# A change to a kernel

A Trainium2 kernel in raw Bass. Each change is traced through the code before it is run; then its result is given, and at the end why.

## The inputs

The reference program's inputs, by name, type and shape:

~~~text
x: float32 [16, 56, 256]
ctx_1024: float32 [16, 1500, 128]
mask_BxS2_bf1: bool [16, 1500]
L0_xattn_Wq: float32 [256, 2048]
L0_xattn_Wk: float32 [128, 1024]
L0_xattn_Wv: float32 [128, 1024]
L0_xattn_Wo: float32 [2048, 256]
L0_ffn_factors: float32 [8, 256, 256]
L0_ffn_bias: float32 [256]
L1_xattn_Wq: float32 [256, 2048]
L1_xattn_Wk: float32 [128, 2048]
L1_xattn_Wv: float32 [128, 2048]
L1_xattn_Wo: float32 [2048, 256]
L1_xattn_gq: float32 [128]
L1_xattn_gk: float32 [128]
L1_ffn_w_router: float32 [256, 16]
L1_ffn_we1: float32 [16, 256, 128]
L1_ffn_we3: float32 [16, 256, 128]
L1_ffn_we2: float32 [16, 128, 256]
L1_ffn_ws1: float32 [256, 512]
L1_ffn_ws3: float32 [256, 512]
L1_ffn_ws2: float32 [512, 256]
~~~

## The kernel

This version passes the check below. Parts that the changes do not touch are left out, as marked.

~~~python
from collections import namedtuple
from contextlib import ExitStack
import concourse.bass as bass
# ... lines 4 to 9 stand in the diff
AX = mybir.AxisListType
B, QS, D = 16, 56, 256
S, C = 1500, 128
H, HD, G0 = 16, 128, 8
KT, NT = 125, 12
QW, HALF = H * QS, H * QS // 2
TT, NTT = 112, 8
KC = D // 128
RANK, E, HS = 8, 16, 512
NEXP = E + HS // 128
# ... lines 20 to 26 stand in the diff
NG = 4
DVE_G = 3
STEPS = ["MMMMMA"] * 3 + ["MMMNNA"] * 3 + ["NNNNNA"] * 2 + ["TNNNNNA"] + ["NNNNNA"] * 3
SIDE = "".join(STEPS)
NSIDE = len(SIDE)
STEP_AT = [sum(len(x) for x in STEPS[:t]) for t in range(NT + 1)]
SIDE_V = sum(x != "A" for x in SIDE)
SIDE_A = SIDE.count("A")
assert (SIDE.count("M"), SIDE.count("N"), SIDE_A) == (QBLK * NMC, NT * DVE_G, NT) and NSIDE % 2 == 1
def need(eng, sem, value):
    if isinstance(value, int) and value <= 0:
        return
    eng.wait_ge(sem, value)
def side_number(k):
    return SIDE[:k].count(SIDE[k])
def side_done(s, batch, k):
    if SIDE[k] == "A":
        return s.side_act, SIDE_A * batch + SIDE[:k + 1].count("A")
    return s.side_dve, SIDE_V * batch + sum(x != "A" for x in SIDE[:k + 1])
def layer_norm_vector(dve, m, s):
# ... lines 47 to 52 left out
    dve.tensor_scalar(m.vareps[:, :], m.meanvar[:, :, 1], LN_EPS, None, ALU.add).then_inc(s.ln_var, 1)
    dve.wait_ge(s.ln_std, 1)
    dve.reciprocal(m.rstd[:, :], m.std[:, :]).then_inc(s.ln_rstd, 1)
    dve.wait_ge(s.ln_rstd, 1)
    for j in range(NTT):
        dve.tensor_scalar(m.xn[:, j, :], m.x[:, j, :], m.meanvar[:, j, 0:1], m.rstd[:, j:j + 1],
                          ALU.subtract, ALU.mult).then_inc(s.xn, 1)
# ... lines 60 to 63 left out
def semaphores(sem, tag, names):
    return namedtuple("Semaphores", names)(*[sem(f"{tag}_{n}") for n in names])
class Buffers:
    pass
class Banks:
    def __init__(self, jobs, sems, count=8):
        self.jobs, self.sems, self.count = jobs, sems, count
    def number(self, n):
        return sum(j[0] == self.jobs[n][0] for j in self.jobs[:n + 1])
    def wait_free(self, pe, n):
        if n >= self.count:
            pe.wait_ge(self.sems[self.jobs[n - self.count][0]], self.number(n - self.count))
def before_attention(nc, m, a, tag, sem):
    s = semaphores(sem, tag, LN_SEMAPHORES + ["ld_x", "ld_mask", "ld_const", "ld_w0", "ld_w1", "const", "ready", "on_act", "on_dve", "xnT",
                 "fold", "w_hi", "g_hi", "mcount"])
    jobs = [("act", "fold", i) for i in range(8)]
# ... lines 80 to 84 left out
    with ExitStack() as ctx:
        sb = lambda n, sh, dt: ctx.enter_context(nc.sbuf_tensor(f"{tag}_{n}", sh, dt))
# ... lines 87 to 97 left out
        def _(sp):
            sp.dma_start(wqT[:, :, :], a.wqT0).then_inc(s.ld_w0, 16)
            sp.dma_start(wkT0[:, :, :], a.wkT0).then_inc(s.ld_w0, 16)
            sp.dma_start(m.x[:, :, :], a.x).then_inc(s.ld_x, 16)
            sp.dma_start(wkT1[:, :, :], a.wkT1).then_inc(s.ld_w1, 16)
            sp.dma_start(wk1[:, :], a.wk1).then_inc(s.ld_w1, 16)
# ... lines 104 to 109 stand in the diff
            act.wait_ge(s.ld_w1, 32)
            act.activation(m.norm_hi[:, DVE_G * 512:], wk1[:, :], ACT.Copy).then_inc(s.w_hi, 1)
            for n, (who, kind, i) in enumerate(jobs):
                bank = bk[n % 8]
                if kind == "fold":
                    act.wait_ge(s.ready, n + 1)
                    act.activation(fold[:, 2 * i:2 * i + 2, :, :], bank[:, :], ACT.Copy, scale=SCALE).then_inc(s.on_act, 1)
                elif kind == "gram":
                    act.wait_ge(s.ready, n + 1)
                    act.activation(m.norm_hi[:, 512 * i:512 * i + 512], bank[:, :], ACT.Copy).then_inc(s.g_hi, 1)
                elif kind == "turn":
                    act.wait_ge(s.ready, n + 1)
                    act.activation(m.xnT[:, i // 2, HALF * (i % 2):HALF * (i % 2) + HALF], bank[:, 0:HALF],
                                   ACT.Copy).then_inc(s.on_act, 1)
                elif who == "act":
                    act.wait_ge(s.ready, n + 1)
                    h, half = i // 2, i % 2
                    act.activation(m.qs[:, 8 * half:8 * half + 8, h, :],
                                   bank[:, 0:HALF].rearrange("p (b q) -> p b q", q=QS), ACT.Copy).then_inc(s.on_act, 1)
        @block.vector
        def _(dve):
            dve.memset(m.ones[:, :], 1.0).then_inc(s.const, 1)
            dve.memset(m.ones8[:, :].bitcast(F32), 1.0).then_inc(s.const, 1)
            dve.memset(m.eps[:, :], RMS_EPS).then_inc(s.const, 1)
            dve.wait_ge(s.ld_x, 16)
            layer_norm_vector(dve, m, s)
            dve.wait_ge(s.ld_mask, 16)
            dve.tensor_scalar(m.mask_bias[:, :, :], masku[:, :, :], MASKED, -MASKED, ALU.mult, ALU.add).then_inc(s.const, 1)
            dve.tensor_copy(maskf[:, :, :], masku[:, :, :]).then_inc(s.mcount, 1)
            dve.wait_ge(s.mcount, 1)
            dve.tensor_reduce(msum[:, :], maskf[:, :, :], AX.X, ALU.add).then_inc(s.mcount, 1)
# ... lines 141 to 143 left out
            for n, (who, kind, i) in enumerate(jobs):
# ... lines 145 to 148 left out
                if kind == "gram":
                    dve.wait_ge(s.g_hi, i + 1)
                    cols = slice(512 * i, 512 * i + 512)
                    dve.tensor_tensor(m.norm_lo[:, cols], bank[:, :], m.norm_hi[:, cols].bitcast(F32),
                                      ALU.subtract).then_inc(s.on_dve, 1)
                elif kind == "valid":
                    dve.tensor_scalar(m.valid[:, :], bank[:, 0:B], 1.0, None, ALU.min).then_inc(s.on_dve, 1)
                else:
                    h, half = i // 2, i % 2
                    dve.tensor_copy(m.qs[:, 8 * half:8 * half + 8, h, :],
                                    bank[:, 0:HALF].rearrange("p (b q) -> p b q", q=QS)).then_inc(s.on_dve, 1)
        @block.tensor
        def _(pe):
            for n, (who, kind, i) in enumerate(jobs):
# ... lines 163 to 176 left out
                        last = pe.matmul(bank[:, 128 * c:128 * c + 128], wkT1[:, h, :], wkT1[:, h, :],
                                         start=True, stop=True)
                elif kind == "valid":
                    pe.wait_ge(s.mcount, 2)
                    pe.wait_ge(s.const, 1)
# ... lines 182 to 188 stand in the diff
                        last = pe.transpose(bank[:, TT * c:TT * c + TT], m.xn[:, j, 128 * (i // 2):128 * (i // 2) + 128],
                                            m.ident[0:TT, 0:TT])
                else:
                    if i == 0:
                        pe.wait_ge(s.on_act, 12)
                    h, half = i // 2, i % 2
                    for kc in range(KC):
                        last = pe.matmul(bank[:, 0:HALF], fold[:, h, kc, :], m.xnT[:, kc, HALF * half:HALF * half + HALF],
# ... lines 197 to 225 stand in the diff
            msq = sb("msq", [KT, NT, 12], F32)
            msqa = sb("msqa", [KT, NT, 4], F32)
# ... lines 228 to 238 stand in the diff
            with eng.Fori(1, B // 2 - 1) as i:
                body(2 * i, 0, True, True)
# ... lines 241 to 256 stand in the diff
            def body(b, par, nxt, nxt2):
                if nxt:
                    load_nat(b + 1, 1 - par)
                if nxt2:
                    load_land(b + 2)
                    if first:
# ... lines 263 to 272 left out
        def _(act):
            def high_parts(b, par):
                act.wait_ge(s.ld_land, 16 * (b + 1))
                need(act, s.scores, NT * (b - 1))
                act.activation(chi[par][:, :], land[:, :], ACT.Copy).then_inc(s.ctx_hi, 1)
# ... lines 278 to 286 stand in the diff
                if t == 0:
                    need(act, s.rk_pre, 2 * b)
                bank = side[(k + par) % 2]
                for c in range(4):
                    sq = bank[0:KT, 128 * c:128 * c + 128]
                    last = act.activation(sq, sq, ACT.Square, accum_out=msqa[:, t, c:c + 1])
                last.then_inc(s.side_act, 1)
            def exp(b, par, t):
                if first:
                    act.wait_ge(s.scores, NT * b + t + 1)
                    src = slots[0:KT, slot_of(par, t), :, 0:HALF]
# ... lines 298 to 311 stand in the diff
                if first:
                    act.activation(dst, psO[:, :, 0:HALF], ACT.Copy, scale=m.valid[:, bass.ds(b, 1)]).then_inc(s.o_raw, 1)
                else:
# ... lines 315 to 353 stand in the diff
                    q, v = side_done(s, b - 1, SIDE.rindex("M"))
# ... lines 355 to 377 stand in the diff
                mask_row(1)
            batches(pool, body)
        @block.vector
        def _(dve):
            def max_chunk(b, par, k):
                i = side_number(k)
                j, c = i // NMC, i % NMC
                dve.wait_ge(s.side_pe, NSIDE * b + k + 1)
                if i == 0:
                    dve.wait_ge(s.mask_row, b + 1)
                    need(dve, s.negmax, b)
                bank = side[(k + par) % 2][0:TT, 0:MC]
                dve.sem_inc(s.dve_passed, 1)
                dve.tensor_tensor_reduce(bank, bank, mrow[:, MC * c:MC * c + MC], 1.0, -3.0e38, ALU.add, ALU.max,
                                         mx[:, j, c:c + 1]).then_inc(s.side_dve, 1)
                if i == QBLK * NMC - 1:
                    q, v = side_done(s, b, k)
                    dve.wait_ge(q, v)
                    dve.tensor_reduce(negmax[:, :], mx[:, :, :], AX.X, ALU.max, negate=True).then_inc(s.negmax, 1)
            def spread_shift(b, par, k):
                dve.wait_ge(s.side_pe, NSIDE * b + k + 1)
                need(dve, s.scores, NT * (b - 1))
                src = side[(k + par) % 2][0:QBLK, 0:TT].unsqueeze(1).to_broadcast([QBLK, QBLK, TT])
                dve.tensor_tensor(shift[par][:, :].rearrange("p (j c) -> p j c", c=TT), src,
                                  m.diag[:, :].rearrange("p (j c) -> p j c", c=TT), ALU.mult).then_inc(s.side_dve, 1)
            def norms(b, par, k):
# ... lines 404 to 412 stand in the diff
                dve.wait_ge(s.side_pe, NSIDE * b + k + 1)
# ... lines 414 to 420 stand in the diff
                {"M": max_chunk, "N": norms, "T": spread_shift}[SIDE[k]](b, par, k)
            def norms_out(b):
                dve.wait_ge(s.side_dve, SIDE_V * (b + 1))
                dve.wait_ge(s.side_act, SIDE_A * (b + 1))
                dst = m.rk[:, bass.ds(b, 1), :, :].rearrange("p o t h -> p (o t) h")
                dve.tensor_scalar(dst[:, :, 0:12], msq[:, :, :], 1.0 / HD, RMS_EPS, ALU.mult, ALU.add).then_inc(s.rk_pre, 1)
                dve.tensor_scalar(dst[:, :, 12:16], msqa[:, :, :], 1.0 / HD, RMS_EPS, ALU.mult, ALU.add).then_inc(s.rk_pre, 1)
            def scale_scores(b, par, t):
                dve.wait_ge(s.scores, NT * b + t + 1)
                need(dve, s.probs, NT * b + t - 1)
                src = slots[0:KT, slot_of(par, t), :, 0:HALF].rearrange("p a (h q) -> p a h q", q=QS)
# ... lines 432 to 509 stand in the diff
                if k == 0:
                    pe.wait_ge(s.ctx_hi, b + 1)
                    pe.wait_ge(s.q_hi, b + 1)
                if k >= 2:
                    pe.wait_ge(*side_done(s, b, k - 2))
                elif not (isinstance(b, int) and b == 0):
                    pe.wait_ge(*side_done(s, b - 1, k - 2 + NSIDE))
                if kind == "M":
                    j, c = i // NMC, i % NMC
                    last = pe.matmul(bank[0:TT, 0:MC], qhi[par][:, TT * j:TT * j + TT], chi[par][:, MC * c:MC * c + MC],
                                     start=True, stop=True)
                elif kind == "T":
                    pe.wait_ge(s.negmax, b + 1)
                    last = pe.transpose(bank[0:QBLK, 0:TT], negmax[:, :], m.ident[0:TT, 0:TT])
                else:
                    t, g = (i // DVE_G, i % DVE_G) if kind == "N" else (i, DVE_G)
                    keys, cols = slice(KT * t, KT * t + KT), slice(512 * g, 512 * g + 512)
                    if kind == "A":
                        if t == 0:
                            pe.wait_ge(s.ctx_lo, b + 1)
                        pe.matmul(bank[0:KT, :], clo[par][:, keys], m.norm_hi[:, cols], start=True, stop=False)
                    pe.matmul(bank[0:KT, :], chi[par][:, keys], m.norm_lo[:, cols], start=kind == "N", stop=False)
# ... lines 532 to 558 stand in the diff
    jobs += [("dve", "out", i) for i in range(4)]
    jobs += [("act", "turn", i) for i in range(4)]
    jobs += [("dve", "ffn", j) for j in range(NTT)]
    jobs += [("act", "turn2", i) for i in range(4)]
    banks = Banks(jobs, {"act": s.on_act, "dve": s.on_dve})
    with ExitStack() as ctx:
        sb = lambda n, sh, dt: ctx.enter_context(nc.sbuf_tensor(f"{tag}_{n}", sh, dt))
# ... lines 566 to 570 left out
        fac = sb("fac", [128, KC, RANK, D], F32)
# ... lines 572 to 577 left out
        sq = [sb(f"sq{i}", [HD, HALF], F32) for i in range(2)]
        std = [sb(f"std{i}", [HD, HALF], F32) for i in range(2)]
        qn = [sb(f"qn{i}", [HD, HALF], F32) for i in range(2)]
        block = ctx.enter_context(nc.Block())
        NQ = 2 * H
        first_q = len(jobs)
# ... lines 584 to 589 stand in the diff
            sp.dma_start(wq[:, :, :], a.wq1).then_inc(s.ld_wq, 16)
            sp.dma_start(wkT[:, :, :], a.wkT1).then_inc(s.ld_wk, 16)
            sp.dma_start(gains[:, :], a.gains).then_inc(s.ld_g, 16)
        @block.scalar
        def _(act):
            for n, (who, kind, i) in enumerate(jobs):
# ... lines 596 to 603 left out
                act.wait_ge(s.ready, n + 1)
                if kind == "vo":
                    act.activation(vo[:, 2 * i:2 * i + 2, :], bank[:, :], ACT.Copy).then_inc(s.on_act, 1)
                elif kind == "outT":
                    act.activation(yT[:, i // 2, HALF * (i % 2):HALF * (i % 2) + HALF], bank[:, 0:HALF],
                                   ACT.Copy).then_inc(s.on_act, 1)
                else:
                    act.activation(m.xnT[:, i // 2, HALF * (i % 2):HALF * (i % 2) + HALF], bank[:, 0:HALF],
                                   ACT.Copy).then_inc(s.on_act, 1)
            for n in range(NQ + 3):
                if n < NQ:
                    act.wait_ge(s.q, n + 1)
                    need(act, s.ms, n - 1)
                    act.activation(sq[n % 2][:, :], bk[n % 4][:, 0:HALF], ACT.Square).then_inc(s.sq, 1)
                if 1 <= n <= NQ:
                    act.wait_ge(s.ms, n)
                    need(act, s.rinv, n - 2)
                    act.activation(std[(n - 1) % 2][:, :], bk[4 + (n - 1) % 2][:, 0:HALF], ACT.Sqrt, bias=m.eps[:, 0:1],
                                   scale=1.0 / HD).then_inc(s.std, 1)
                if n >= 3:
                    k = n - 3
                    act.wait_ge(s.qf, k + 1)
                    act.activation(m.qs[:, 8 * (k % 2):8 * (k % 2) + 8, k // 2, :],
# ... lines 627 to 632 stand in the diff
            dve.tensor_scalar(gain[:, :], gains[:, 0:1], gains[:, 1:2], SCALE, ALU.mult, ALU.mult).then_inc(s.gain, 1)
            for n, (who, kind, i) in enumerate(jobs):
                bank = bk[n % 8]
                if kind == "turn" and i == 0:
                    dve.wait_ge(s.on_dve, 4)
                    layer_norm_vector(dve, m, s1)
                    dve.wait_ge(s.ld_bias, 16)
                    dve.wait_ge(s1.xn, NTT)
                    dve.tensor_tensor(m.x[:, :, :], m.x[:, :, :], bias[:, :].unsqueeze(1).to_broadcast([TT, NTT, D]),
                                      ALU.add).then_inc(s.bias, 1)
                    dve.wait_ge(s.rk_std, 1)
                    dve.reciprocal(m.rk[:, :, :, :], m.rk[:, :, :, :]).then_inc(s.rk_inv, 1)
                if kind == "turn2" and i == 0:
                    dve.wait_ge(s.on_dve, 4 + NTT)
# ... lines 647 to 649 left out
                dve.wait_ge(s.ready, n + 1)
                if kind == "out":
                    dve.tensor_tensor(m.x[:, 2 * i:2 * i + 2, :], bank[0:TT, :].rearrange("p (j d) -> p j d", d=D),
                                      m.x[:, 2 * i:2 * i + 2, :], ALU.add).then_inc(s.on_dve, 1)
                else:
                    if i == 0:
                        dve.wait_ge(s.bias, 1)
                    dve.scalar_tensor_tensor(m.x[:, i, :], bank[0:TT, 0:D], float(RANK) ** -0.5, m.x[:, i, :],
                                             ALU.mult, ALU.add).then_inc(s.on_dve, 1)
            dve.wait_ge(s.gain, 1)
            for n in range(NQ):
                dve.wait_ge(s.std, n + 1)
                need(dve, s.qf, n - 1)
                dve.reciprocal(qn[n % 2][:, :], std[n % 2][:, :]).then_inc(s.rinv, 1)
# ... lines 664 to 725 left out
def after_attention(nc, m, a, out, tag, sem):
    s = semaphores(sem, tag, LN_SEMAPHORES + ["ld_wv", "ld_wo", "ld_r", "ready", "on_act", "on_dve", "logit", "exp", "rt", "cw", "st",
                 "ld_e0", "ld_e1", "h1", "h3", "silu", "hid", "y", "add", "cwe", "st_out"])
    jobs = [("act", "vo", i) for i in range(8)]
# ... lines 730 to 734 left out
    with ExitStack() as ctx:
        sb = lambda n, sh, dt: ctx.enter_context(nc.sbuf_tensor(f"{tag}_{n}", sh, dt))
# ... lines 737 to 864 left out
        def _(pe):
            for n, (who, kind, i) in enumerate(jobs):
# ... lines 867 to 900 left out
                last.then_inc(s.ready, 1)
            pe.wait_ge(s.logit, 2)
            def body(e, par):
# ... lines 904 to 916 left out
                for j in range(NTT):
# ... lines 918 to 920 left out
                    last = pe.matmul(bk[4 + j // 2][0:TT, D * (j % 2):D * (j % 2) + D], hid[par][:, TT * j:TT * j + TT],
                                     w[:, 512:512 + D], start=True, stop=True)
                    if j % 2 == 1:
                        last.then_inc(s.y, 1)
            experts(pe, body)
def build(nc, a, out):
    with ExitStack() as ctx:
# ... lines 928 to 954 stand in the diff
def kernel(**inputs):
    import numpy as np
    import concourse.bacc as bacc
    from concourse import mybir as _mybir
    from concourse.bass_utils import run_bass_kernel_spmd as run
# ... lines 960 to 969 left out
    arrays = {
        "x": c(i["x"].reshape(8, 112, 256).transpose(1, 0, 2)),
        "ctxT": c(ctx.transpose(2, 0, 1)),
        "ctxN": c(ctx.reshape(16, 12, 125, 128).transpose(0, 2, 1, 3)),
        "mask": c(mask),
# ... lines 975 to 980 stand in the diff
        "factors": c(i["L0_ffn_factors"].reshape(8, 2, 128, 256).transpose(2, 1, 0, 3)),
        "bias": i["L0_ffn_bias"].reshape(1, 256),
        "wq1": chunks(i["L1_xattn_Wq"]), "wkT1": heads(i["L1_xattn_Wk"], 16), "wvT1": heads(i["L1_xattn_Wv"], 16),
        "wk1": c(i["L1_xattn_Wk"][:, 1536:]),
# ... lines 985 to 997 left out
~~~

## The check

Each version is built for the chip and then run in the instruction-level simulator with its race detector on. The run must end, and the outputs must be finite and agree with the reference within bounds. A version can fail by a data race, a semaphore race, a deadlock, NaN or inf, wrong values, a read of memory that it has not written, or a refusal by the build. The simulator fills memory that was never written with NaN and refuses most reads of bytes that still belong to an earlier tile.

## Change 1, to the kernel above

~~~diff
--- before.py
+++ after.py
@@ -4,6 +4,7 @@
 from concourse import mybir
 F32 = mybir.dt.float32
 F32R = mybir.dt.float32r
+BF16 = mybir.dt.bfloat16
 U8 = mybir.dt.uint8
 ALU = mybir.AluOpType
 ACT = mybir.ActivationFunctionType
@@ -20,7 +21,7 @@
 TOPK = 4
 LN_EPS = 1e-5
 RMS_EPS = 1e-5
-MASKED = 30000.0
+MASKED = 32768.0
 SCALE = float(HD) ** -0.5
 MC, NMC = 500, 3
 QBLK = 8
@@ -104,6 +105,8 @@
             sp.dma_start(masku[:, :, :], a.mask_cols).then_inc(s.ld_mask, 16)
             sp.dma_start(m.ident[:, :], a.ident).then_inc(s.ld_const, 16)
             sp.dma_start(m.diag[:, :], a.diag).then_inc(s.ld_const, 16)
+            sp.dma_start(m.row_of[:, :, :], a.row_of).then_inc(s.ld_const, 16)
+            sp.dma_start(m.pick[:, :, :], a.pick).then_inc(s.ld_const, 16)
         @block.scalar
         def _(act):
             layer_norm_scalar(act, m, s)
@@ -182,7 +185,7 @@
                     last = pe.matmul(bank[:, 0:B], m.ones[0:KT, :], msum[:, :], start=True, stop=True)
                 elif kind == "turn":
                     if i == 0:
-                        pe.wait_ge(s.ld_const, 32)
+                        pe.wait_ge(s.ld_const, 64)
                         pe.wait_ge(s.xn, NTT)
                     for c in range(4):
                         j = 4 * (i % 2) + c
@@ -197,29 +200,33 @@
                                          start=kc == 0, stop=kc == KC - 1)
                 last.then_inc(s.ready, 1)
 def attention(nc, m, a, tag, sem, first):
-    names = ["ld_land", "ld_nat0", "ld_nat1", "ld_mask", "ctx_hi", "ctx_lo", "q_hi", "q_lo", "nat_hi", "xq", "mask_row",
-             "scores", "scaled", "probs", "pv", "acc", "den", "inv", "o_raw", "o_done", "side_pe", "side_dve",
-             "side_act", "negmax", "shift", "rk_pre", "dve_passed", "pool_passed"]
-    s = semaphores(sem, tag, names)
-    ld_nat = [s.ld_nat0, s.ld_nat1]
+    s = semaphores(sem, tag, [
+        "ld_land", "ld_nat", "ld_mask", "ctx_hi", "ctx_lo", "q_hi", "q_lo", "nat_hi", "nat_lo", "xq", "mask_row",
+        "scores", "scaled", "probs", "p_hi", "p_lo0", "p_lo1", "pv", "acc", "den", "inv", "spread", "o_raw", "o_done",
+        "side_pe", "side_dve", "side_act", "negmax", "rk_pre", "dve_passed", "pool_passed"])
     consumed = s.probs if first else s.scaled
+    LAG = 1 if first else 2
+    NP = 2 if first else 3
+    POOL_LO = NT // 2 if first else 0
     with ExitStack() as ctx:
         sb = lambda n, sh, dt: ctx.enter_context(nc.sbuf_tensor(f"{tag}_{n}", sh, dt))
         psum = lambda n, sh: ctx.enter_context(nc.psum_tensor(f"{tag}_{n}", sh, F32))
         land = sb("land", [C, S], F32)
         chi = [sb(f"chi{i}", [C, S], F32R) for i in range(2)]
         clo = [sb(f"clo{i}", [C, S], F32R) for i in range(2)]
-        nat = [sb(f"nat{i}", [KT, NT, C], F32) for i in range(2)]
+        nat = sb("nat", [KT, NT, C], F32)
+        nhi = [sb(f"nhi{i}", [KT, NT, C], F32R) for i in range(2)]
+        nlo = [sb(f"nlo{i}", [KT, NT, C], F32R) for i in range(2)]
         qhi = [sb(f"qhi{i}", [C, QW], F32R) for i in range(2)]
         qlo = [sb(f"qlo{i}", [C, QW], F32R) for i in range(2)]
-        P = [sb(f"probs{i}", [KT, QW], F32) for i in range(3)]
-        acc = [sb(f"acc{i}", [KT, QW], F32) for i in range(2)]
-        inv = sb("inv", [128, QW], F32)
+        P = [sb(f"probs{i}", [KT, QW], F32) for i in range(NP)]
+        phi = [sb(f"phi{i}", [KT, QW], F32R) for i in range(NP)]
+        plo = [sb(f"plo{i}", [KT, QW], F32R) for i in range(NP)]
+        acc = sb("acc", [KT, QW], F32)
+        inv = sb("inv", [QBLK, TT], F32)
         if first:
-            nathi = sb("nathi", [KT, NT, C], F32R)
-            xq = sb("xq", [KT, NT, C], F32)
             masku = sb("masku", [TT, S], U8)
-            mrow = sb("mrow", [TT, S], F32)
+            mrow = sb("mrow", [TT, S], BF16)
             mx = sb("mx", [TT, QBLK, NMC], F32)
             negmax = sb("negmax", [TT, QBLK], F32)
             shift = [sb(f"shift{i}", [QBLK, QW], F32R) for i in range(2)]
@@ -228,11 +235,19 @@
             side = [psum(f"side{i}", [128, 512]) for i in range(2)]
         else:
             scaled = [sb(f"scaled{i}", [KT, QW], F32) for i in range(2)]
+            norm_banks = psum("norm", [128, 2, 512])
         slots = psum("slots", [128, 2, 2, 512])
         psO = psum("psO", [128, 2, 512])
         block = ctx.enter_context(nc.Block())
         def slot_of(par, t):
-            return par if t == 0 else (par + 1 + t) % 2
+            return (par, 1 - par)[t] if first and t < 2 else (par + 1 + t) % 2 if first else t % 2
+        def norm_slot(par):
+            return slots[:, par, :, :] if first else norm_banks[:, :, :]
+        def low_done(eng, b, t):
+            if POOL_LO:
+                eng.wait_ge((s.p_lo0, s.p_lo1)[t % 2], POOL_LO * b + t // 2 + 1)
+            else:
+                eng.wait_ge(s.p_lo1, NT * b + t + 1)
         def batches(eng, body):
             body(0, 0, True, True)
             body(1, 1, True, True)
@@ -241,16 +256,21 @@
                 body(2 * i + 1, 1, True, True)
             body(B - 2, 0, True, False)
             body(B - 1, 1, False, False)
+        def ahead(b, par, t, nxt):
+            if t + LAG < NT:
+                return [(b, par, t + LAG)]
+            return [(b + 1, 1 - par, t + LAG - NT)] if nxt else []
         @block.sync
         def _(sp):
             def load_land(b):
                 need(sp, s.ctx_lo, b)
                 sp.dma_start(land[:, :], a.ctxT[:, bass.ds(b, 1), :]).then_inc(s.ld_land, 16)
             def load_nat(b, par):
-                need(sp, s.pv, NT * (b - 1))
                 if first:
-                    need(sp, s.xq, b - 1)
-                sp.dma_start(nat[par][:, :, :], a.ctxN[bass.ds(b, 1), :, :, :]).then_inc(ld_nat[par], 16)
+                    need(sp, s.side_dve, SIDE_V * b)
+                else:
+                    need(sp, s.nat_lo, b)
+                sp.dma_start(nat[:, :, :], a.ctxN[bass.ds(b, 1), :, :, :]).then_inc(s.ld_nat, 16)
             def load_mask(b):
                 need(sp, s.mask_row, b)
                 sp.dma_start(masku[:, :], a.mask[bass.ds(b, 1), :].to_broadcast([TT, S])).then_inc(s.ld_mask, 16)
@@ -278,9 +298,9 @@
                 act.activation(qhi[par][:, :], m.qs[:, bass.ds(b, 1), :, :].rearrange("p o h q -> p (o h q)"),
                                ACT.Copy).then_inc(s.q_hi, 1)
             def nat_high(b, par):
-                act.wait_ge(ld_nat[par], 16 * (b // 2 + 1))
-                need(act, s.xq, b)
-                act.activation(nathi[:, :, :], nat[par][:, :, :], ACT.Copy).then_inc(s.nat_hi, 1)
+                act.wait_ge(s.ld_nat, 16 * (b + 1))
+                need(act, s.pv, NT * (b - 1))
+                act.activation(nhi[par][:, :, :], nat[:, :, :], ACT.Copy).then_inc(s.nat_hi, 1)
             def norms(b, par, k):
                 t = side_number(k)
                 act.wait_ge(s.side_pe, NSIDE * b + k + 1)
@@ -298,14 +318,19 @@
                 else:
                     act.wait_ge(s.scaled, NT * b + t + 1)
                     src = scaled[t % 2][:, :].rearrange("p (a c) -> p a c", a=2)
-                need(act, s.pv, NT * b + t - 2)
-                need(act, s.acc, (NT - 1) * b + (max(1, t - 3) if t >= 3 else t - 2))
-                dst = P[t % 3][:, :].rearrange("p (a c) -> p a c", a=2)
+                need(act, s.pv, NT * b + t + 1 - NP)
+                if t >= NP:
+                    need(act, s.acc, (NT - 1) * b + max(1, t - NP))
+                else:
+                    need(act, s.acc, (NT - 1) * b + t + 1 - NP)
+                dst = P[t % NP][:, :].rearrange("p (a c) -> p a c", a=2)
                 if first:
                     bias = m.mask_bias[:, bass.ds(b, 1), t].rearrange("p o -> p o")
                     act.activation(dst, src, ACT.Exp, bias=bias).then_inc(s.probs, 1)
                 else:
                     act.activation(dst, src, ACT.Exp).then_inc(s.probs, 1)
+                act.wait_ge(s.probs, NT * b + t + 1)
+                act.activation(phi[t % NP][:, :], P[t % NP][:, :], ACT.Copy).then_inc(s.p_hi, 1)
             def values_out(b):
                 act.wait_ge(s.pv, NT * b + NT)
                 dst = m.qs[:, bass.ds(b, 1), :, :].rearrange("p o (a h) q -> p (o a) (h q)", a=2)
@@ -315,39 +340,41 @@
                     act.activation(dst, psO[:, :, 0:HALF], ACT.Copy).then_inc(s.o_raw, 1)
             def body(b, par, nxt, nxt2):
                 for t in range(NT):
-                    if t < NT - 1:
-                        exp(b, par, t + 1)
-                    else:
-                        if nxt2:
-                            high_parts(b + 2, par)
-                        if nxt:
-                            exp(b + 1, 1 - par, 0)
+                    if t == NT - LAG and nxt2:
+                        high_parts(b + 2, par)
+                    for tile in ahead(b, par, t, nxt):
+                        exp(*tile)
+                    if nxt and t == 1:
+                        nat_high(b + 1, 1 - par)
                     if first and nxt:
-                        if t == 1:
-                            nat_high(b + 1, 1 - par)
                         for k in range(STEP_AT[t], STEP_AT[t + 1]):
                             if SIDE[k] == "A":
                                 norms(b + 1, 1 - par, k)
                 values_out(b)
             high_parts(0, 0)
-            if first:
-                nat_high(0, 0)
+            nat_high(0, 0)
             act.wait_ge(s.ctx_lo, 1)
             high_parts(1, 1)
             if first:
                 for k in range(NSIDE):
                     if SIDE[k] == "A":
                         norms(0, 0, k)
-            exp(0, 0, 0)
+            for t in range(LAG):
+                exp(0, 0, t)
             batches(act, body)
         @block.gpsimd
         def _(pool):
             def low_parts(b, par):
                 pool.wait_ge(s.ctx_hi, b + 1)
                 pool.tensor_tensor(clo[par][:, :], land[:, :], chi[par][:, :].bitcast(F32), ALU.subtract).then_inc(s.ctx_lo, 1)
-                pool.wait_ge(s.q_hi, b + 1)
-                pool.tensor_tensor(qlo[par][:, :], m.qs[:, bass.ds(b, 1), :, :].rearrange("p o h q -> p (o h q)"),
-                                   qhi[par][:, :].bitcast(F32), ALU.subtract).then_inc(s.q_lo, 1)
+                if first:
+                    pool.wait_ge(s.q_hi, b + 1)
+                    pool.tensor_tensor(qlo[par][:, :], m.qs[:, bass.ds(b, 1), :, :].rearrange("p o h q -> p (o h q)"),
+                                       qhi[par][:, :].bitcast(F32), ALU.subtract).then_inc(s.q_lo, 1)
+            def nat_low(b, par):
+                pool.wait_ge(s.nat_hi, b + 1)
+                pool.tensor_tensor(nlo[par][:, :, :], nat[:, :, :], nhi[par][:, :, :].bitcast(F32),
+                                   ALU.subtract).then_inc(s.nat_lo, 1)
             def mask_row(b):
                 pool.wait_ge(s.ld_mask, 16 * (b + 1))
                 if not (isinstance(b, int) and b == 0):
@@ -355,23 +382,33 @@
                     pool.wait_ge(q, v)
                 pool.sem_inc(s.pool_passed, 1)
                 pool.tensor_scalar(mrow[:, :], masku[:, :], MASKED, -MASKED, ALU.mult, ALU.add).then_inc(s.mask_row, 1)
+            def prob_low(b, par, t):
+                pool.wait_ge(s.p_hi, NT * b + t + 1)
+                pool.tensor_tensor(plo[t % NP][:, :], P[t % NP][:, :], phi[t % NP][:, :].bitcast(F32),
+                                   ALU.subtract).then_inc(s.p_lo0, 1)
             def add(b, par, t):
                 pool.wait_ge(s.probs, NT * b + t + 1)
                 if t == 1:
-                    need(pool, s.den, b - 1)
-                    pool.tensor_tensor(acc[par][:, :], P[0][:, :], P[1][:, :], ALU.add).then_inc(s.acc, 1)
+                    need(pool, s.den, b)
+                    pool.tensor_tensor(acc[:, :], P[0][:, :], P[1][:, :], ALU.add).then_inc(s.acc, 1)
                 else:
                     pool.wait_ge(s.acc, (NT - 1) * b + t - 1)
-                    pool.tensor_tensor(acc[par][:, :], acc[par][:, :], P[t % 3][:, :], ALU.add).then_inc(s.acc, 1)
+                    pool.tensor_tensor(acc[:, :], acc[:, :], P[t % NP][:, :], ALU.add).then_inc(s.acc, 1)
             def body(b, par, nxt, nxt2):
-                for t in range(1, NT):
-                    add(b, par, t)
+                for t in range(NT):
+                    if POOL_LO and t % 2 == 0:
+                        prob_low(b, par, t)
+                    if t > 0:
+                        add(b, par, t)
+                    if t == 3 and nxt and first:
+                        nat_low(b + 1, 1 - par)
                     if t == 8 and first and nxt2:
                         mask_row(b + 2)
                 if nxt2:
                     low_parts(b + 2, par)
             low_parts(0, 0)
             if first:
+                nat_low(0, 0)
                 mask_row(0)
             low_parts(1, 1)
             if first:
@@ -404,9 +441,8 @@
                 i = side_number(k)
                 t, g = i // DVE_G, i % DVE_G
                 if i == 0:
-                    dve.wait_ge(s.nat_hi, b + 1)
-                    need(dve, s.side_dve, SIDE_V * b)
-                    dve.scalar_tensor_tensor(xq[:, :, :], nat[par][:, :, :], 2.0, nathi[:, :, :].bitcast(F32),
+                    dve.wait_ge(s.nat_lo, b + 1)
+                    dve.scalar_tensor_tensor(nat[:, :, :], nat[:, :, :], 2.0, nhi[par][:, :, :].bitcast(F32),
                                              ALU.mult, ALU.subtract).then_inc(s.xq, 1)
                     dve.wait_ge(s.xq, b + 1)
                     need(dve, s.rk_pre, 2 * b)
@@ -414,7 +450,7 @@
                 bank = side[(k + par) % 2]
                 for c in range(4):
                     u = bank[0:KT, 128 * c:128 * c + 128]
-                    last = dve.tensor_tensor_reduce(u, u, xq[:, t, :], 1.0, 0.0, ALU.mult, ALU.add,
+                    last = dve.tensor_tensor_reduce(u, u, nat[:, t, :], 1.0, 0.0, ALU.mult, ALU.add,
                                                     msq[:, t, 4 * g + c:4 * g + c + 1])
                 last.then_inc(s.side_dve, 1)
             def side_job(b, par, k):
@@ -432,78 +468,125 @@
                 rk = m.rk[:, bass.ds(b, 1), t, :].rearrange("p o (a h) -> p (o a) h", a=2).unsqueeze(3)
                 dve.tensor_tensor(scaled[t % 2][:, :].rearrange("p (a h q) -> p a h q", a=2, q=QS), src,
                                   rk.to_broadcast([KT, 2, H // 2, QS]), ALU.mult).then_inc(s.scaled, 1)
+            def prob_low(b, par, t):
+                dve.wait_ge(s.p_hi, NT * b + t + 1)
+                dve.tensor_tensor(plo[t % NP][:, :], P[t % NP][:, :], phi[t % NP][:, :].bitcast(F32),
+                                  ALU.subtract).then_inc(s.p_lo1, 1)
+            def nat_low(b, par):
+                dve.wait_ge(s.nat_hi, b + 1)
+                dve.tensor_tensor(nlo[par][:, :, :], nat[:, :, :], nhi[par][:, :, :].bitcast(F32),
+                                  ALU.subtract).then_inc(s.nat_lo, 1)
+            def query_low(b, par):
+                dve.wait_ge(s.q_hi, b + 1)
+                dve.tensor_tensor(qlo[par][:, :], m.qs[:, bass.ds(b, 1), :, :].rearrange("p o h q -> p (o h q)"),
+                                  qhi[par][:, :].bitcast(F32), ALU.subtract).then_inc(s.q_lo, 1)
+            def invert(b, par):
+                dve.wait_ge(s.den, b + 1)
+                dve.reciprocal(inv[:, :], norm_slot(par)[0:QBLK, 0, 0:TT]).then_inc(s.inv, 1)
             def normalise(b, par):
-                dve.wait_ge(s.den, b + 1)
-                need(dve, s.o_done, b)
-                dve.reciprocal(inv[:, :].rearrange("p (a c) -> p a c", a=2), slots[:, par, :, 0:HALF]).then_inc(s.inv, 1)
-                dve.wait_ge(s.inv, b + 1)
+                dve.wait_ge(s.spread, b + 1)
                 dve.wait_ge(s.o_raw, b + 1)
-                o = m.qs[:, bass.ds(b, 1), :, :].rearrange("p o h q -> p (o h q)")
-                dve.tensor_tensor(o, o, inv[:, :], ALU.mult).then_inc(s.o_done, 1)
+                o = m.qs[:, bass.ds(b, 1), :, :].rearrange("p o (a h) q -> p (o a) (h q)", a=2)
+                dve.tensor_tensor(o, norm_slot(par)[:, :, 0:HALF], o, ALU.mult).then_inc(s.o_done, 1)
             def body(b, par, nxt, nxt2):
+                start = isinstance(b, int) and b == 0
                 for t in range(NT):
                     if not first:
-                        if t < NT - 1:
-                            scale_scores(b, par, t + 1)
-                        elif nxt:
-                            scale_scores(b + 1, 1 - par, 0)
+                        for tile in ahead(b, par, t, nxt):
+                            scale_scores(*tile)
+                    if t == 0 and not start:
+                        invert(b - 1, par)
+                    if t == 1 and not start:
+                        normalise(b - 1, par)
+                    if POOL_LO:
+                        if t % 2:
+                            prob_low(b, par, t)
+                    elif t < NT - 1:
+                        prob_low(b, par, t + 1)
                     elif nxt:
+                        prob_low(b + 1, 1 - par, 0)
+                    if not first and nxt and t == 4:
+                        nat_low(b + 1, 1 - par)
+                    if first and nxt:
                         for k in range(STEP_AT[t], STEP_AT[t + 1]):
                             if SIDE[k] != "A":
                                 side_job(b + 1, 1 - par, k)
+                if not first and nxt2:
+                    query_low(b + 2, par)
                 if first and nxt:
                     norms_out(b + 1)
-                normalise(b, par)
             if first:
                 for k in range(NSIDE):
                     if SIDE[k] != "A":
                         side_job(0, 0, k)
                 norms_out(0)
             else:
-                scale_scores(0, 0, 0)
+                nat_low(0, 0)
+                query_low(0, 0)
+                query_low(1, 1)
+                for t in range(LAG):
+                    scale_scores(0, 0, t)
+                prob_low(0, 0, 0)
             batches(dve, body)
+            invert(B - 1, 0)
+            normalise(B - 1, 0)
         @block.tensor
         def _(pe):
-            def scores(b, par, t):
+            def scores_half(b, par, t, half):
                 slot = slot_of(par, t)
-                if t == 0:
-                    pe.wait_ge(s.ctx_lo, b + 1)
-                    pe.wait_ge(s.q_lo, b + 1)
-                    if first:
-                        pe.wait_ge(*side_done(s, b, SIDE.index("T")))
-                    need(pe, consumed, NT * b - 1)
-                elif t == 1:
-                    pe.wait_ge(consumed, NT * b + 1)
-                elif t == 2:
-                    need(pe, s.inv, b)
-                else:
-                    pe.wait_ge(consumed, NT * b + t - 1)
+                if half == 0:
+                    if t == 0:
+                        pe.wait_ge(s.ctx_lo, b + 1)
+                        pe.wait_ge(s.q_lo, b + 1)
+                        if first:
+                            pe.wait_ge(*side_done(s, b, SIDE.index("T")))
+                    if not first:
+                        need(pe, consumed, NT * b + t - 1)
+                    elif t < 3:
+                        need(pe, consumed, NT * b + (t - 1 if t != 2 else 2))
+                    elif t == 3:
+                        need(pe, s.o_done, b)
+                    else:
+                        pe.wait_ge(consumed, NT * b + t - 1)
                 keys = slice(KT * t, KT * t + KT)
-                for a_ in range(2):
-                    cols = slice(HALF * a_, HALF * a_ + HALF)
-                    out = slots[0:KT, slot, a_, 0:HALF]
-                    pe.matmul(out, clo[par][:, keys], qhi[par][:, cols], start=True, stop=False)
-                    pe.matmul(out, chi[par][:, keys], qlo[par][:, cols], start=False, stop=False)
-                    last = pe.matmul(out, chi[par][:, keys], qhi[par][:, cols], start=False, stop=not first)
-                    if first:
-                        last = pe.matmul(out, m.ones8[:, :], shift[par][:, cols], start=False, stop=True)
-                last.then_inc(s.scores, 1)
-            def values(b, par, t):
-                pe.wait_ge(s.probs, NT * b + t + 1)
-                if t == 0:
-                    pe.wait_ge(ld_nat[par], 16 * (b // 2 + 1))
-                    need(pe, s.o_raw, b)
-                for a_ in range(2):
-                    last = pe.matmul(psO[:, a_, 0:HALF], nat[par][:, t, :], P[t % 3][:, HALF * a_:HALF * a_ + HALF],
-                                     start=t == 0, stop=t == NT - 1)
-                last.then_inc(s.pv, 1)
+                cols = slice(HALF * half, HALF * half + HALF)
+                out = slots[0:KT, slot, half, 0:HALF]
+                pe.matmul(out, clo[par][:, keys], qhi[par][:, cols], start=True, stop=False)
+                pe.matmul(out, chi[par][:, keys], qlo[par][:, cols], start=False, stop=False)
+                last = pe.matmul(out, chi[par][:, keys], qhi[par][:, cols], start=False, stop=not first)
+                if first:
+                    last = pe.matmul(out, m.ones8[:, :], shift[par][:, cols], start=False, stop=True)
+                if half == 1:
+                    last.then_inc(s.scores, 1)
+            def values_half(b, par, t, half):
+                if half == 0:
+                    low_done(pe, b, t)
+                    pe.wait_ge(s.p_hi, NT * b + t + 1)
+                    if t == 0:
+                        pe.wait_ge(s.nat_lo, b + 1)
+                        need(pe, s.o_raw, b)
+                cols = slice(HALF * half, HALF * half + HALF)
+                out = psO[:, half, 0:HALF]
+                pe.matmul(out, nlo[par][:, t, :], phi[t % NP][:, cols], start=t == 0, stop=False)
+                pe.matmul(out, nhi[par][:, t, :], plo[t % NP][:, cols], start=False, stop=False)
+                last = pe.matmul(out, nhi[par][:, t, :], phi[t % NP][:, cols], start=False, stop=t == NT - 1)
+                if half == 1:
+                    last.then_inc(s.pv, 1)
             def sums(b, par):
                 pe.wait_ge(s.acc, (NT - 1) * (b + 1))
-                pe.wait_ge(consumed, NT * b + NT)
-                for a_ in range(2):
-                    last = pe.matmul(slots[:, par, a_, 0:HALF], m.ones[0:KT, :], acc[par][:, HALF * a_:HALF * a_ + HALF],
+                if first:
+                    pe.wait_ge(consumed, NT * B if isinstance(b, int) and b == B - 1 else NT * (b + 1) + 1)
+                need(pe, s.o_done, b)
+                for j in range(QBLK):
+                    last = pe.matmul(norm_slot(par)[0:QBLK, 0, 0:TT], m.row_of[0:KT, j, :], acc[:, TT * j:TT * j + TT],
+                                     start=j == 0, stop=j == QBLK - 1)
+                last.then_inc(s.den, 1)
+            def spread(b, par):
+                pe.wait_ge(s.inv, b + 1)
+                for j in range(QBLK):
+                    last = pe.matmul(norm_slot(par)[:, j // 4, TT * (j % 4):TT * (j % 4) + TT], m.pick[:, j, :], inv[:, :],
                                      start=True, stop=True)
-                last.then_inc(s.den, 1)
+                last.then_inc(s.spread, 1)
             def side_job(b, par, k):
                 kind, i = SIDE[k], side_number(k)
                 bank = side[(k + par) % 2]
@@ -532,27 +615,38 @@
                     last = pe.matmul(bank[0:KT, :], chi[par][:, keys], m.norm_hi[:, cols], start=False, stop=True)
                 last.then_inc(s.side_pe, 1)
             def body(b, par, nxt, nxt2):
+                start = isinstance(b, int) and b == 0
                 for t in range(NT):
-                    if t < NT - 1:
-                        scores(b, par, t + 1)
-                    elif nxt:
-                        scores(b + 1, 1 - par, 0)
-                    jobs = range(STEP_AT[t], STEP_AT[t + 1]) if first and nxt else range(0)
-                    for k in jobs[:len(jobs) // 2]:
-                        side_job(b + 1, 1 - par, k)
-                    values(b, par, t)
-                    for k in jobs[len(jobs) // 2:]:
-                        side_job(b + 1, 1 - par, k)
-                sums(b, par)
+                    jobs = list(range(STEP_AT[t], STEP_AT[t + 1])) if first and nxt else []
+                    def side_jobs(count):
+                        for k in jobs[:count]:
+                            side_job(b + 1, 1 - par, k)
+                        del jobs[:count]
+                    for half in range(2):
+                        for tile in ahead(b, par, t, nxt):
+                            scores_half(*tile, half)
+                        side_jobs(1 + half)
+                    if t == 0 and not start:
+                        sums(b - 1, par)
+                    if t == 1 and not start:
+                        spread(b - 1, par)
+                    values_half(b, par, t, 0)
+                    side_jobs(1)
+                    values_half(b, par, t, 1)
+                    side_jobs(len(jobs))
             if first:
                 for k in range(NSIDE):
                     side_job(0, 0, k)
-            scores(0, 0, 0)
+            for t in range(LAG):
+                for half in range(2):
+                    scores_half(0, 0, t, half)
             batches(pe, body)
+            sums(B - 1, 0)
+            spread(B - 1, 0)
 def between_layers(nc, m, a, tag, sem):
     s1 = semaphores(sem, tag + "1", LN_SEMAPHORES)
     s2 = semaphores(sem, tag + "2", LN_SEMAPHORES)
-    s = semaphores(sem, tag, ["ld_wv", "ld_wo", "ld_fac", "ld_bias", "ld_wq", "ld_wk", "ld_g", "ready", "on_act", "on_dve", "fac",
+    s = semaphores(sem, tag, ["ld_x", "ld_wv", "ld_wo", "ld_fac", "ld_bias", "ld_wq", "ld_wk", "ld_g", "ready", "on_act", "on_dve", "fac",
                  "gain", "rk_std", "rk_inv", "q", "sq", "ms", "std", "rinv", "qn", "qf", "q_out", "bias"])
     jobs = [("act", "vo", i) for i in range(8)]
     jobs += [("act", "outT", i) for i in range(4)]
@@ -584,6 +678,7 @@
         @block.sync
         def _(sp):
             sp.dma_start(wvT[:, :, :], a.wvT0).then_inc(s.ld_wv, 16)
+            sp.dma_start(m.x[:, :, :], a.x).then_inc(s.ld_x, 16)
             sp.dma_start(wo[:, :, :], a.wo0).then_inc(s.ld_wo, 16)
             sp.dma_start(fac[:, :, :, :], a.factors).then_inc(s.ld_fac, 16)
             sp.dma_start(bias[:, :], a.bias.to_broadcast([TT, D])).then_inc(s.ld_bias, 16)
@@ -627,6 +722,7 @@
                                    bk[6 + k % 2][:, 0:HALF].rearrange("p (b q) -> p b q", q=QS), ACT.Copy).then_inc(s.q_out, 1)
         @block.vector
         def _(dve):
+            dve.wait_ge(s.ld_x, 16)
             dve.wait_ge(s.ld_fac, 16)
             dve.tensor_reduce(fsum[:, :, :], fac[:, :, :, :].rearrange("p k r d -> p k d r"), AX.X, ALU.add).then_inc(s.fac, 1)
             dve.wait_ge(s.ld_g, 16)
@@ -928,27 +1024,33 @@
         sb = lambda n, sh, dt: ctx.enter_context(nc.sbuf_tensor(n, sh, dt))
         sem = lambda n: ctx.enter_context(nc.semaphore(n))
         m = Buffers()
-        m.x = sb("x", [TT, NTT, D], F32)
         m.qs = sb("qs", [128, B, H, QS], F32)
         m.rk = sb("rk", [KT, B, NT, H], F32)
         m.ident = sb("ident", [128, 128], F32)
         m.ones = sb("ones", [128, 128], F32)
-        m.ones8 = sb("ones8", [QBLK, KT], F32R)
-        m.diag = sb("diag", [QBLK, QW], F32)
+        m.row_of = sb("row_of", [128, QBLK, QBLK], F32)
+        m.pick = sb("pick", [QBLK, QBLK, 128], F32)
         m.eps = sb("eps", [128, 1], F32)
-        m.mask_bias = sb("mask_bias", [KT, B, NT], F32)
-        m.valid = sb("valid", [128, B], F32)
-        m.norm_hi = sb("norm_hi", [C, NG * 512], F32R)
-        m.norm_lo = sb("norm_lo", [C, NG * 512], F32R)
         def with_norm_buffers(run, *args):
             with ExitStack() as inner:
                 add = lambda n, sh: inner.enter_context(nc.sbuf_tensor(f"{args[0]}_{n}", sh, F32))
+                if run is before_attention:
+                    m.x = add("x", [TT, NTT, D])
                 m.xn, m.xnT = add("xn", [TT, NTT, D]), add("xnT", [128, KC, QW])
                 m.stats, m.meanvar = add("stats", [TT, NTT, 6]), add("meanvar", [TT, NTT, 2])
                 m.vareps, m.std, m.rstd = add("vareps", [TT, NTT]), add("std", [TT, NTT]), add("rstd", [TT, NTT])
                 run(*args[1:])
-        with_norm_buffers(before_attention, "pre", nc, m, a, "pre", sem)
-        attention(nc, m, a, "l0", sem, True)
+        with ExitStack() as only:
+            for_first = lambda n, sh, dt: only.enter_context(nc.sbuf_tensor(n, sh, dt))
+            m.ones8 = for_first("ones8", [QBLK, KT], F32R)
+            m.diag = for_first("diag", [QBLK, QW], F32)
+            m.mask_bias = for_first("mask_bias", [KT, B, NT], F32)
+            m.valid = for_first("valid", [128, B], F32)
+            m.norm_hi = for_first("norm_hi", [C, NG * 512], F32R)
+            m.norm_lo = for_first("norm_lo", [C, NG * 512], F32R)
+            with_norm_buffers(before_attention, "pre", nc, m, a, "pre", sem)
+            attention(nc, m, a, "l0", sem, True)
+        m.x = sb("x", [TT, NTT, D], F32)
         with_norm_buffers(between_layers, "mid", nc, m, a, "mid", sem)
         attention(nc, m, a, "l1", sem, False)
         with_norm_buffers(after_attention, "post", nc, m, a, out, "post", sem)
@@ -975,6 +1077,8 @@
         "mask_cols": c(mask.reshape(16, 12, 125).transpose(2, 0, 1)),
         "ident": np.eye(128, dtype=np.float32),
         "diag": np.repeat(np.eye(8, dtype=np.float32), 112, axis=1),
+        "row_of": c(np.broadcast_to(np.eye(8, dtype=np.float32), (128, 8, 8))),
+        "pick": np.repeat(np.eye(8, dtype=np.float32)[:, :, None], 128, axis=2),
         "tri": np.tril(np.ones((16, 16), np.float32), -1).reshape(1, 16, 16),
         "wqT0": heads(i["L0_xattn_Wq"], 16), "wkT0": heads(i["L0_xattn_Wk"], 8), "wvT0": heads(i["L0_xattn_Wv"], 8),
         "wo0": c(i["L0_xattn_Wo"].reshape(16, 128, 256).transpose(1, 0, 2)),
~~~

### Trace

1. The diff in order.
 - `MASKED` becomes 32768.0; BF16 is added.
 - Two more constant loads, `row_of` and `pick`; `ld_const` wait 32 to 64.
 - Attention: new semaphores; `LAG`, `NP`; `nat` single, `nhi/nlo/phi/plo` new; `acc` single; `inv` is [8, 112]; `mrow` BF16; a `norm` PSUM pair in layer 1.
 - `slot_of`, `norm_slot`, `low_done` and `ahead` set slots and lookahead.
 - Sync: `load_nat` waits on `side_dve` or `nat_lo`.
 - ACT: `nat_high` in both layers, `exp` also writes `phi`.
 - Pool: `nat_low`, `prob_low`, `add` into one `acc`.
 - DVE: `xq` is written over `nat`; `invert` and `normalise` for batch b-1 run at t = 0 and 1 of batch b.
 - PE: half-tile scores and values, `sums`/`spread` for b-1 inside body b, side jobs interleaved differently.
 - `m.x` is freed after the first phase and reloaded in the middle phase under `ld_x`; host arrays added.

2. Constants. Four DMAs each add 16 to `ld_const`, so 64 means all landed. The PE waits for it before the "turn" jobs, and attention follows in another block. `row_of` and `pick` are therefore written before `sums` and `spread` read them. Closed.

3. Space in layer 0, bytes per partition. Attention: land 6000, chi/clo 24000, nat 6144, nhi/nlo 24576, qhi/qlo 14336, P/phi/plo 6 × 3584 = 21504, acc 3584, inv 448, masku 1500, mrow 3000, mx/negmax 128, shift 7168, msq/msqa 768: 113156. Outside: qs 57344, rk 3072, ident and ones 1024, row_of 256, pick 4096, eps 4, ones8 500, diag 3584, mask_bias 768, valid 64, norm_hi/lo 16384: 87096. The sum of 200252 is about 195.6 KiB, below the roughly 208 KiB that the Trainium skill's SBUF page gives as usable. Layer 1 comes to about 192500. PSUM is 2 + 4 + 2 = 8 banks in both. Fits.

4. Slots in layer 0 with par = 0: t = 0, 1, 2, 3 take slots 0, 1, 1, 0, and t = 11 takes 0. Does t = 2 overwrite t = 1 unread? It waits `consumed >= NT*b + 2`, tile 1 read. Tile 3 shares slot 0 with tile 0 and with the normalising of b-1; it waits `o_done >= b`, and `sums(b-1)` waits `consumed >= NT*b + 1`, tile 0 read. For t = 0 the last user is tile 10 of b-1 (slot 1 - par' = par), and the wait is `NT*b - 1`. All ordered.

5. Probability buffers, NP = 2. `exp` of tile t waits `pv >= NT*b + t - 1`, which is values of tile t-2, and `acc` up to t-2 (t = 2: 1, t = 3: 1, t = 0: 11b - 1 for tile 10). `plo` is read only by values after `low_done`. Pool posts even tiles on `p_lo0`, DVE odd ones on `p_lo1`, each 6 per batch; `POOL_LO*b + t//2 + 1` matches. No race.

6. `nat` overwritten in place: DVE waits `nat_lo >= b + 1`; Pool's `nat_low` waited for `nat_hi`, so ACT and Pool have both read it. The next `load_nat(b)` waits `side_dve >= SIDE_V*b`, all norms of b-1. `nhi[par]` is rewritten after `pv >= NT*(b-1)`. Ordered.

7. Does body(0) finish in layer 0? `start` is true, so DVE begins at t = 0 with `side_job(1, 1, k)`, k = 0..4. PE issues scores(0,1) half 0, k = 0, half 1, k = 1 and 2; k = 2 waits for `side_done(s, 1, 0)`, which DVE posts freely. `nat_high(1)` at ACT t = 1 needs `ld_nat >= 32`; its load needs `side_dve >= SIDE_V`, posted in the preamble. `nat_low(1)` follows `add(0, 3)` on Pool, which needs exp of tile 3, issued by ACT at t = 2. Nothing in these printed lines blocks.

8. Now body(1), PE, t = 0. `STEP_AT[0:2]` = 0, 6, so `jobs` is [0..5] for batch 2. The loop `for half in range(2)` calls `side_jobs(1 + half)`: half 0 takes k = 0; half 1 takes k = 1 and k = 2. Only after the loop comes `if t == 0 and not start: sums(b - 1, par)`, which posts `den`.
 In `side_job`, k = 0 waits for step NSIDE-2 of batch 1 and k = 1 for step NSIDE-1, both served in body(0). For k = 2 the line is `if k >= 2: pe.wait_ge(*side_done(s, b, k - 2))`, here `side_done(s, 2, 0)`. `SIDE[0]` is "M", so the wait is `side_dve >= SIDE_V*2 + 1`.

9. Which instruction posts that value? DVE's `max_chunk` for batch 2, k = 0. DVE body(1) at t = 0 starts with `if t == 0 and not start: invert(b - 1, par)`, and `invert` opens with `dve.wait_ge(s.den, b + 1)`, here `den >= 1`. The side-job loop stands below it in the same iteration; nothing of batch 2 is issued earlier, since body(0) handles batch 1 only.
 Could `den` reach 1 elsewhere? Its only increment is `last.then_inc(s.den, 1)` in `sums`, and `sums(0, ...)` is called only in PE body(1) at t = 0, after `side_jobs(2)`.

10. The cycle: PE stands at side job k = 2 waiting for DVE's first side job of batch 2; DVE stands at `invert(0)` waiting for `den`, which PE posts after k = 2. A wait at the head of an engine's stream holds the later instructions of that stream; the Trainium skill's tensor page allows only weight loads to pass matmuls on PE, and describes DVE as strict FIFO. Could ACT or Pool break it? Neither increments `side_dve` or `den`. Pool meanwhile waits at `add(1, 1)` for `den >= 1` too.

11. Is the count k = 2 right, given `del jobs[:count]`? After the first call the list is [1..5]; the second call takes [1, 2]. Yes. Had the second call taken one job, PE would have reached `sums`; as written it does not.

12. Other places. `m.x` in the middle phase is loaded under `ld_x`, and DVE waits for it before its "out" adds. `normalise` reads one PSUM input and one SBUF input, legal for VectorE. In layer 1 there are no side jobs, so the same placement of `invert` has no matching cycle. Left-out lines hold none of the increments in step 10.

13. Weighing: no data race or missing space was found ahead of the second batch of layer 0, and the mutual wait in steps 8 to 10 occurs on every schedule at batch 1. The expected outcome is a stop with PE, DVE and Pool all waiting, before any output is written.

Verdict before the run: it deadlocks (chance of passing: 3 in 100).

### Result

The version deadlocked.

~~~text
DeadlockException: Deadlock detected!
simulate(): machine quiescent with 10 timeline(s) still parked — deadlock:
  Core 0: PE waits for DVE, DVE waits for PE.
  The program has branches, so an instruction said to be still to come may never run.
  Core 0: PE is stuck at I-4804 (Matmult, kernel.py:602): l0_side_dve (Sem145) is 122 and must be >= 123. DVE I-12388 (ISA, kernel.py:428) would add 1, but comes 4 instructions after I-2647, where DVE is stuck; 243 more instructions would add to it.
  Core 0: DVE is stuck at I-2647 (Reciprocal, kernel.py:485): l0_den (Sem139) is 0 and must be >= 1. PE I-4814 (Matmult, kernel.py:581) would add 1, but comes 9 instructions after I-4804, where PE is stuck; 5 more instructions would add to it.
  Core 0: SP is stuck at I-11904 (FusedRegOps, just before kernel.py:273): l0_side_dve (Sem145) is 122 and must be >= 183. DVE I-12388 (ISA, kernel.py:428) would add 1, but comes 4 instructions after I-2647, where DVE is stuck; 243 more instructions would add to it.
  Core 0: PL is stuck at I-1712 (TensorTensor, kernel.py:393): l0_den (Sem139) is 0 and must be >= 1. PE I-4814 (Matmult, kernel.py:581) would add 1, but comes 9 instructions after I-4804,
~~~

## Trying a fix

Steps 8 to 11 found it: PE stuck at `l0_side_dve` 122, needing 123; DVE at `l0_den` 0, needing 1. At t = 1, job k = 8 would likewise precede `spread` while `normalise` holds k = 6. One job per half frees both; the message is cut at PL.

~~~diff
--- before.py
+++ after.py
@@ -626,5 +626,5 @@
                         for tile in ahead(b, par, t, nxt):
                             scores_half(*tile, half)
-                        side_jobs(1 + half)
+                        side_jobs(1)
                     if t == 0 and not start:
                         sums(b - 1, par)
~~~

Before `sums` only k = 0 and 1 are issued, and before `spread` only k = 6 and 7; their waits name jobs of the previous batch or step. `side_jobs(len(jobs))` still issues every remaining job in order, so counts and space stay unchanged. The later batches, batch-end handovers and all of layer 1 have not run yet. Their printed waits trace cleanly, but a race or wrong value hidden by this stop remains possible. Chance of passing: 85 in 100.

The patched version passed the check.

The run confirms the new order: the check passes through both layers; the patched version was not run on a chip. The patch cures the fault and adds no wait. It gives up one side job ahead of the values at every tile of layer 0 that has side jobs, although only t = 0 and t = 1 needed that: the third job of a step now stands between the two values halves, and the fourth, which stood there, follows the second half. The t = 1 cycle was cured by the same line, and no run tested it alone.

## Why change 1 failed

The rule comes from the code and the message: a wait whose post stands behind it in a cycle of in-order streams never ends. The original kernel had the `k - 2` wait too, but ran `sums(b, par)` and `normalise(b, par)` after the whole tile loop, between the side jobs of batches b + 1 and b + 2. A chip would likely hang too (not run), since its engines honour the same semaphore waits.

The trace in hindsight. The forecast of a deadlock was right, and by the true cause; steps 8 to 10 decided it. Step 11's remark that one job in the second call lets PE reach `sums` is borne out by the patched version.

Step 3 is false: "rk 3072" is the element count per partition; 16·12·16 elements of 4 bytes are 12288 bytes. So "87096" is 96312, "200252" is 209468 (204.6 KiB, 3524 bytes under 208 KiB), and "about 192500" is about 201716. The layout still fits, as the run reached the simulator.

Step 12's "Left-out lines hold none of the increments" was a guess; the message's pairing agrees with it. The cycle at t = 1 around `spread` was not named in the trace.

To carry over. When work of the previous batch is moved into a loop that already interleaves two engines through a lagged wait, write out both engines' instruction order for the first trip that runs it. Check that each post stands ahead of every wait on its engine that depends on the other engine passing it.
